# A change to a kernel

A Trainium2 kernel in raw Bass. Each change is traced through the code before it is run; then its result is given, and at the end why.

## The inputs

From the reference program:

~~~python
kernel_name = 'mk_conv_preact_d2_conv_nhwc256_9af07e'
~~~

The reference program's inputs, by name, type and shape:

~~~text
x: float32 [16, 112, 112, 256]
L0_conv_kernel: float32 [3, 3, 256, 1]
L1_conv_ca_w1: float32 [16, 256]
L1_conv_ca_w2: float32 [256, 16]
L1_conv_lsa_w: float32 [7, 7, 2, 1]
L1_conv_A: float32 [1, 16]
L1_conv_d_w: float32 [1, 1]
L1_conv_d_b: float32 [1]
L1_conv_B_w: float32 [16, 1]
L1_conv_B_b: float32 [16]
L1_conv_C_w: float32 [16, 1]
L1_conv_C_b: float32 [16]
L1_conv_bn_gamma: float32 [256]
L1_conv_bn_beta: float32 [256]
~~~

## The kernel

This version passes the check below. Parts that the changes do not touch are left out, as marked.

~~~python
import concourse.bass as bass
from concourse import mybir
from contextlib import ExitStack
def binary_conv_then_gated_ssm_block(
    nc: bass.Bass,
    x_d: bass.AP,
    conv_k_d: bass.AP,
    w1_d: bass.AP,
    w2_d: bass.AP,
    lsa_d: bass.AP,
    A_d: bass.AP,
    d_w_d: bass.AP,
# ... lines 13 to 20 left out
):
# ... lines 22 to 27 left out
    P = 128
    NB, H, W, C = x_d.shape
    HW = H * W
    NJ = C // P
    GS = C // 32
    RS = 16
    NS = H // RS
    SP = RS * W
    NT = SP // P
    TG = NT // 2
    TP = TG * P
    RT = TP // W
    HB = RT // 2 * W
    NTILE = NS * NJ * 2
# ... lines 42 to 48 left out
    NRED = w1_d.shape[2]
# ... lines 50 to 55 left out
    assert HB * 2 == TP and NT % 2 == 0 and NB % GI == 0
# ... lines 57 to 62 left out
    with ctx:
# ... lines 64 to 72 left out
        xm = [stage[:, 3 * SP + b * TP:3 * SP + (b + 1) * TP] for b in range(2)]
# ... lines 74 to 81 left out
        SQ = TP // 4
        srow = [hsum[:, SP // 2 + b * 2 * SQ:SP // 2 + (b + 1) * 2 * SQ].rearrange("p (a n) -> p a n", a=2)
                for b in range(2)]
        scratch = sb("scratch", [P, 4 * TP], fp16)
        packed, low_p = ([scratch[:, (2 * k + b) * TP:(2 * k + b + 1) * TP] for b in range(2)] for k in range(2))
# ... lines 87 to 91 left out
        groups = sb("groups", [P, P])
        over_c = sb("over_c", [P, 32])
        lowsum_p = sb("lowsum_p", [P, NJ, NS])
        ones3 = sb("ones3", [3, P], bf16)
        w1 = sb("w1", [P, NJ, NRED])
        w2 = sb("w2", [NRED, C])
        xsum_p = sb("xsum_p", [P, NJ, 2 * NS])
        x1max_p = sb("x1max_p", [P, NJ, 2 * NS])
        x1sq_p = sb("x1sq_p", [P, NJ, NS])
        xsum = sb("xsum", [P, NJ])
        mean0 = sb("mean0", [P, NJ])
        nmean0 = sb("nmean0", [P, NJ])
        st = sb("st", [P, 16, NJ])
        fc_in = sb("fc_in", [P, NJ, 2])
        hid2 = sb("hid2", [NRED, 2])
        hid = sb("hid", [NRED, 1])
        cur = sb("cur", [P, 2, NJ])
        gbias = sb("gbias", [P, NJ])
        par = sb("par", [P, NB, 2 * NJ])
        bnsum = sb("bnsum", [P, NB, 2 * NJ])
        pmax = sb("pmax", [P, 2 * NS, TG])
        gammas = sb("gammas", [P, NJ])
        betas = sb("betas", [P, NJ])
        psum = pb("psum", [P, 8 * 512])
        bank = [psum[:, b * 1024:(b + 1) * 1024] for b in range(4)]
# ... lines 117 to 127 stand in the diff
            return t[:, j, s * SP:(s + 1) * SP]
        NU = H2 // RT
        assert NU == NS and NTILE == 4 * NU and NU >= 4
        def unit_px(u, part):
            p0 = part * H2 * W + u * TP
            return p0, p0 + TP
        def unit_part(j, u, part):
            p0, p1 = unit_px(u, part)
            return xt[:, j, p0:p1]
        def unit(j, u):
            return xt[:, j, :].rearrange("p (a n) -> p a n", a=2)[:, :, u * TP:(u + 1) * TP]
        def banks(t, n):
            return t.rearrange("p (b n) -> p b n", n=512)[:, :, 0:n]
        class Steps:
            def __init__(self, eng, done, base):
                self.eng, self.done, self.base, self.n = eng, done, base, 0
            def __call__(self, ins):
                ins.then_inc(self.done, 1)
                self.n += 1
                self.eng.wait_ge(self.done, self.base + self.n)
        holds = sem("holds")
        def hold(eng, done, value):
            eng.wait_ge(done, value)
            eng.sem_inc(holds, 1)
        scol = sb("scol", [P, 6])
# ... lines 153 to 163 left out
        evacuated = sem("evacuated")
# ... lines 165 to 169 left out
        unpack_in = sem("unpack_in")
# ... lines 171 to 174 left out
        stored = [sem(f"stored{u}") for u in range(NU)]
        sums_made = sem("sums_made")
        st_made = sem("st_made")
        st_steps = sem("st_steps")
        var_made = sem("var_made")
        ln_made = sem("ln_made")
        rstd_made = sem("rstd_made")
        fc_in_made = sem("fc_in_made")
        hid_made = sem("hid_made")
        hid_in = sem("hid_in")
        gate_made = sem("gate_made")
        gexp_in = sem("gexp_in")
        gexp_made = sem("gexp_made")
        gate_in = sem("gate_in")
        g_in = [sem(f"g_in{b}") for b in range(4)]
        gated = sem("gated")
        maxed = sem("maxed")
        sum_out = [sem(f"sum_out{b}") for b in range(2)]
        max_turned = sem("max_turned")
        reduced = sem("reduced")
        summed = sem("summed")
        averaged = sem("averaged")
        feats_out = sem("feats_out")
        SIGN_STEPS = 2 * NJ + NJ * NU
        ST1, ST2, ST3, ST5, ST6 = 7, 6, 8, 1, 6
# ... lines 200 to 205 stand in the diff
            @block.sync
            def _(sp):
                def load_x(i, p):
                    p0, p1 = unit_px(p // 2, p % 2)
                    sp.dma_start(xin[p % 3], x_strips[i, p0:p1, :].rearrange("(p t) c -> p t c", t=TG)
                                 ).then_inc(x_in[p % 3], 16)
                def load_next_x(i, p):
                    sp.wait_ge(turned, i * NTILE + 2 * (p - 3) + 2)
                    load_x(i, p)
                def load_g(i, c):
                    sp.dma_start(xg[c % 4], x1_d[i, :, :, c * TP:(c + 1) * TP].rearrange("j c n -> c j n")
                                 ).then_inc(g_in[c % 4], 16)
                def load_next_g(i, c):
                    sp.wait_ge(maxed, i * NP + c - 3)
                    sp.wait_ge(summed, i * NP + c - 3)
                    load_g(i, c)
                def store(i, u):
                    sp.wait_ge(added, i * NTILE + 4 * (u + 1))
                    for part in range(2):
                        p0, p1 = unit_px(u, part)
                        sp.dma_start(x1_d[i, :, :, p0:p1].rearrange("j c n -> c j n"),
                                     xt[:, :, p0:p1]).then_inc(stored[u], 16)
                def sums_out(i, s):
                    sp.wait_ge(averaged, i * NP + 2 * s + 2)
                    sp.dma_start(feat_d[0, i, s * SP:(s + 1) * SP].rearrange("(a q n) -> q a n", a=2, q=4),
                                 srow[s % 2][0:P:32, :, :]).then_inc(sum_out[s % 2], 16)
                def max_out(i):
                    sp.wait_ge(reduced, i * NRED_STEPS + NRED_STEPS)
                    sp.dma_start(feat_d[1, i, :].rearrange("(s p t) -> p s t", s=2 * NS, p=P),
                                 pmax[:, :, :]).then_inc(feats_out, 16)
                for dst, src in ((kraw, conv_k_d), (w1, w1_d), (w2, w2_d), (gammas, gamma_d), (betas, beta_d)):
                    sp.dma_start(dst[:], src).then_inc(params_in, 16)
                for p in range(3):
                    load_x(0, p)
                for p in range(3, NP):
                    load_next_x(0, p)
                for src, col in ((A_d[0, :], 0), (B_w_d[:, 0], 1), (B_b_d, 2), (C_w_d[:, 0], 3), (C_b_d, 4)):
                    for i in range(GI):
                        sp.dma_start(scol[i * NST:(i + 1) * NST, col:col + 1],
                                     src.rearrange("(n o) -> n o", o=1)).then_inc(p2_params, 16)
                for src, col in ((d_w_d[0, :], 0), (d_b_d, 1)):
# ... lines 247 to 284 stand in the diff
                for u in range(NU):
                    sp.wait_ge(stored[u], 32 * NB)
                sp.wait_ge(feats_out, 16 * NB + 1)
                for b in range(2):
                    sp.wait_ge(sum_out[b], NB * 16 * turns(b, 2, NS) + 1)
            @block.gpsimd
            def _(pool):
                steps = Steps(pool, consts_made, 0)
                steps(nc.gpsimd.memset(ident[:, :], 0.0))
                steps(nc.gpsimd.affine_select(out=ident[:, :], in_=ident[:, :], compare_op=ALU.not_equal, fill=1.0,
                                              base=0, pattern=[[-1, P]], channel_multiplier=1))
                steps(nc.gpsimd.memset(groups[:, :], 1.0))
                view = groups[:, :].rearrange("p (g c) -> p g c", c=GS)
                steps(nc.gpsimd.affine_select(out=view, in_=view, compare_op=ALU.is_ge, fill=0.0,
                                              base=0, pattern=[[-GS, P // GS], [0, GS]], channel_multiplier=1))
                steps(nc.gpsimd.affine_select(out=view, in_=view, compare_op=ALU.is_ge, fill=0.0,
                                              base=GS - 1, pattern=[[GS, P // GS], [0, GS]], channel_multiplier=-1))
                steps(nc.gpsimd.memset(ones3[:, :], 1.0))
                steps(nc.gpsimd.memset(signs_raw[:, :], HALF))
                steps(nc.gpsimd.memset(over_c[:, :], 1.0 / C))
            @block.scalar
            def _(act):
                nc.scalar.preload_act_table_set("natural_log_exp_and_others")
                for b in range(2):
                    act.sem_inc(sum_out[b], 1)
                def evacuate(i, n, reuse):
                    u, part, j = n // 4, n // 2 % 2, n % 2
                    if reuse and n % 4 == 0:
                        act.wait_ge(stored[u], i * 32)
# ... lines 314 to 320 stand in the diff
                    u, j = divmod(k, NJ)
                    act.wait_ge(convolved, i * (NU * NJ) + k + 1)
                    if not (first and k < 2):
                        act.wait_ge(added, i * NTILE + 2 * k - 2)
                    nc.scalar.activation(packed[k % 2].rearrange("p (b n) -> p b n", b=2),
                                         banks(turn[k % 2], HB), ACT.Identity, bias=border[:, j:j + 1],
                                         accum_out=packsum_p[:, j, u:u + 1]).then_inc(unpack_in, 1)
                def square(i, u, j, first):
                    act.wait_ge(added, i * NTILE + 4 * (u + 1))
                    if not (first and u == 0 and j == 0):
                        act.wait_ge(squared, i * (NU * NJ) + u * NJ + j)
                    nc.scalar.activation(squares.rearrange("p (a n) -> p a n", a=2), unit(j, u),
                                         ACT.Square, bias=nmean0[:, j:j + 1],
                                         accum_out=x1sq_p[:, j, u:u + 1]).then_inc(squared, 1)
                def inverse_deviation(i):
                    act.wait_ge(var_made, i + 1)
                    nc.scalar.activation(st[:, 6, :], st[:, 5, :], ACT.Ln).then_inc(ln_made, 1)
                    act.wait_ge(ln_made, i + 1)
                    nc.scalar.activation(st[:, 7, :], st[:, 6, :], ACT.Exp, scale=-0.5).then_inc(rstd_made, 1)
                def hidden(i):
                    act.wait_ge(hid_made, i + 1)
                    nc.scalar.activation(hid2[:, :], hid_ps, ACT.Relu, accum_out=hid[:, 0:1]).then_inc(hid_in, 1)
                def gate_exp(i):
                    act.wait_ge(gexp_in, i + 1)
                    nc.scalar.activation(st[:, 12, :], st[:, 11, :], ACT.Exp).then_inc(gexp_made, 1)
                def apply_gate(i, c, resident=False):
                    b = c % 4
                    if c == 0:
                        act.wait_ge(gate_in, i + 1)
                    if resident and c >= 4:
                        act.wait_ge(maxed, i * NP + c - 3)
                        act.wait_ge(summed, i * NP + c - 3)
                    if not resident:
                        act.wait_ge(g_in[b], i * (16 * turns(b, 4, NP)) + 16 * (c // 4 + 1))
                    for j in range(NJ):
                        src = xt[:, j, c * TP:(c + 1) * TP] if resident else xg[b][:, j, :]
                        ins = nc.scalar.activation(xg[b][:, j, :], src, ACT.Identity, bias=gbias[:, j:j + 1],
                                                   scale=cur[:, 1, j:j + 1])
                    ins.then_inc(gated, 1)
                def average(i, c):
                    s, b = c // 2, c // 2 % 2
# ... lines 362 to 420 stand in the diff
                    apply_gate(NB - 1, c, True)
                    if c >= 1:
                        average(NB - 1, c - 1)
                average(NB - 1, NP - 1)
            @block.vector
            def _(dve):
                dve.wait_ge(params_in, 80)
                dve.wait_ge(consts_made, 8)
                steps = Steps(dve, taps_made, 0)
                steps(nc.vector.tensor_scalar(kval[:, :, :], kraw[:, :, :], 0.0, 4.0, ALU.is_ge, ALU.mult))
                steps(nc.vector.tensor_scalar(kval[:, :, :], kval[:, :, :], -2.0, None, ALU.add))
                steps(nc.vector.tensor_reduce(border[:, :], kval[:, :, :], AX, ALU.add))
                steps(nc.vector.tensor_scalar(border[:, :], border[:, :], -HALF, None, ALU.mult))
                for j in range(NJ):
                    for t in range(9):
                        steps(nc.vector.tensor_scalar(taps[:, j, t, :], ident[:, :], kval[:, j, t:t + 1], None, ALU.mult))
                def sums_of_x(i):
                    dve.wait_ge(evacuated, i * NTILE + NTILE)
                    nc.vector.tensor_reduce(xsum[:, :], xsum_p[:, :, :], AX, ALU.add).then_inc(xsum_made, 1)
                def mean_of_x(i):
                    steps = Steps(dve, mean_steps, i * 2)
                    dve.wait_ge(grp_made, i + 1)
                    steps(nc.vector.tensor_scalar(mean0[:, :], grp_ps, 1.0 / (GS * HW), None, ALU.mult))
                    steps(nc.vector.tensor_scalar(nmean0[:, :], mean0[:, :], -1.0, None, ALU.mult))
                def compare(dst, rows_of, j, op1, v):
# ... lines 446 to 465 left out
                def add_convolution(i, u, j):
                    k = 2 * u + j
                    b = k % 2
                    base = i * (3 * NU * NJ) + 3 * k
                    dve.wait_ge(unpack_in, i * (NU * NJ) + k + 1)
# ... lines 471 to 483 left out
                def image_sums(i):
                    steps = Steps(dve, st_steps, i * ST_STEPS)
                    dve.wait_ge(added, i * NTILE + NTILE)
# ... lines 487 to 489 left out
                    dve.wait_ge(unpack_steps, i * (3 * NU * NJ) + 3 * NU * NJ)
# ... lines 491 to 521 left out
                def gate_argument(i):
                    steps = Steps(dve, st_steps, i * ST_STEPS + ST1 + ST2 + ST3)
                    dve.wait_ge(gate_made, i + 1)
                    steps(nc.vector.tensor_scalar(st[:, 11, :], gate_ps, -1.0, 80.0, ALU.mult, ALU.min))
# ... lines 526 to 530 left out
                    steps(nc.vector.tensor_scalar(st[:, 13, :], st[:, 12, :], 1.0, None, ALU.add))
                    steps(nc.vector.reciprocal(st[:, 14, :], st[:, 13, :]))
                    steps(nc.vector.tensor_tensor(cur[:, 1, :], rs, st[:, 14, :], ALU.mult))
                    steps(nc.vector.tensor_scalar(cur[:, 0, :], m1, -1.0, None, ALU.mult))
                    steps(nc.vector.tensor_copy(par[:, bass.ds(i, 1), :],
                                                cur[:, :, :].rearrange("p (o a) j -> p o (a j)", o=1)))
                    steps(nc.vector.tensor_tensor(gbias[:, :], cur[:, 0, :], cur[:, 1, :], ALU.mult))
                    dve.sem_inc(gate_in, 1)
                    assert steps.n == ST6
                def max_halves(i, c):
                    dve.wait_ge(gated, i * NP + c + 1)
                    if c >= 2:
                        dve.wait_ge(max_turned, i * NRED_STEPS + 2 * (c - 1))
                    nc.vector.tensor_tensor(xm[c % 2], xg[c % 4][:, 0, :], xg[c % 4][:, 1, :], ALU.max
                                            ).then_inc(maxed, 1)
                def reduce_blocks(i, c):
                    if c == 0:
                        dve.wait_ge(feats_out, i * 16 + 1)
                    for q in range(2):
                        t0, t1 = 4 * q, min(4 * q + 4, TG)
                        dve.wait_ge(max_turned, i * NRED_STEPS + 2 * c + q + 1)
                        nc.vector.tensor_reduce(pmax[:, c, t0:t1],
                                                max_ps[q][:, 0:(t1 - t0) * P].rearrange("p (t c) -> p t c", c=P),
                                                AX, ALU.max).then_inc(reduced, 1)
                sums_of_x(0)
# ... lines 556 to 602 stand in the diff
                for c in range(NP):
                    if c + 1 < NP:
                        max_halves(NB - 1, c + 1)
                    reduce_blocks(NB - 1, c)
            @block.tensor
            def _(pe):
                pe.wait_ge(consts_made, 8)
                def turn_tile(i, n, first=False):
                    p, j = divmod(n, 2)
# ... lines 612 to 629 stand in the diff
                def hidden(i):
                    pe.wait_ge(fc_in_made, i + 1)
                    for j in range(NJ):
                        ins = nc.tensor.matmul(hid_ps, w1[:, j, :], fc_in[:, j, :], start=j == 0, stop=j == NJ - 1)
                    ins.then_inc(hid_made, 1)
                def gate(i):
                    pe.wait_ge(hid_in, i + 1)
                    for j in range(NJ):
                        ins = nc.tensor.matmul(gate_ps[:, j:j + 1], w2[:, j * P:(j + 1) * P], hid[:, :],
                                               start=True, stop=True)
                    ins.then_inc(gate_made, 1)
                def channel_sums(i, c):
# ... lines 642 to 648 stand in the diff
                def blocks_back(i, c):
                    pe.wait_ge(maxed, i * NP + c + 1)
                    for q in range(2):
                        if c >= 1:
                            pe.wait_ge(reduced, i * NRED_STEPS + 2 * c + q - 1)
                        for t in range(4 * q, min(4 * q + 4, TG)):
                            ins = nc.tensor.transpose(max_ps[q][:, (t - 4 * q) * P:(t - 4 * q + 1) * P],
                                                      xm[c % 2].rearrange("c (p t) -> c t p", t=TG)[:, t, :],
                                                      ident[:, :])
                        ins.then_inc(max_turned, 1)
                for n in range(NTILE):
# ... lines 660 to 676 stand in the diff
                                r = u * RT + b * (RT // 2) + dh
                                moving = signs[:, j, r:r + RT // 2, dw:dw + W]
# ... lines 679 to 732 stand in the diff
        def piece(k, n=SP, parts=P):
            return flat[0:parts, k * SP:k * SP + n]
        NQ = NB * NPQ
        assert NQ <= SP and NB * W <= SP
        pix = [piece(k, NQ) for k in range(5)]
        scan_in = [[piece(3 * b + k, TC) for k in range(3)] for b in range(2)]
        decay, bm, hs = ([piece(k + b, TC) for b in range(2)] for k in (6, 8, 10))
        cm = [stage[:, 3 * SP:4 * SP], hsum]
        yrow = [piece(12, TC, GI), piece(13, TC, GI)]
        carry = sb("carry", [P, 1])
        bands = stage[0:H, 0:KS * 2 * H].rearrange(
            "p (d k h) -> p d k h", d=KS, k=2)
        WQ = W + KS - 1
        fpad = [xc[k][0:H, :, :].rearrange("p j n -> p (j n)")[:, 0:NB * WQ].rearrange("p (b w) -> p b w", w=WQ)
                for k in range(2)]
        s_out, y_in = (signs_raw[0:H, 2 * k * SP:2 * (k + 1) * SP].bitcast(fp32)[:, 0:NB * W] for k in range(2))
        assert NB * WQ <= NJ * SP
        split = stage[0:H, SP:3 * SP].bitcast(bf16)[:, 0:3 * NB * W].rearrange(
            "p (k n) -> p k n", k=3)
        p2_consts = sem("p2_consts")
        feat_in = sem("feat_in")
        pads_made = sem("pads_made")
        conv_in = sem("conv_in")
        delta_steps = sem("delta_steps")
# ... lines 757 to 778 left out
        IB = max(1, 512 // W)
        NSB = -(-NB // IB)
        with nc.Block() as block:
# ... lines 782 to 785 left out
            def evac_y(act, n):
# ... lines 787 to 789 left out
                nc.scalar.activation(yrow[n % 2].rearrange("p (b n) -> p b n", b=4),
                                     y_ps, ACT.Identity).then_inc(y_evac, 1)
            @block.sync
            def _(sp):
# ... lines 794 to 804 left out
                for g in range(NGRP):
                    for c in range(NCH):
# ... lines 807 to 810 left out
                        for k, src in ((0, feat_d[0]), (1, ssm_d[0]), (2, ssm_d[1])):
                            rows = src[g * GI:(g + 1) * GI, c * TC:(c + 1) * TC].rearrange("i (o t) -> i o t", o=1)
# ... lines 813 to 827 left out
            def _(pool):
# ... lines 829 to 838 left out
                for n in range(NGRP * NCH):
# ... lines 840 to 843 left out
                    R = GI * NST
# ... lines 845 to 849 left out
            def _(act):
# ... lines 851 to 854 left out
                R = GI * NST
# ... lines 856 to 876 left out
            def _(dve):
# ... lines 878 to 899 left out
                for dh in range(KS):
                    for m in range(2 * KS):
                        dw, k = divmod(m, 2)
                        n, at = dh * 2 * KS + m, (dh * KS + dw) * 2 + k
                        if dh == 0:
                            ins = nc.vector.tensor_scalar(bands[:, dw, k, :], shifts[:, 0:H], lsa[:, at:at + 1],
                                                          None, ALU.mult)
                        else:
                            dve.wait_ge(band_steps, n - 2 * KS + 1)
                            ins = nc.vector.scalar_tensor_tensor(
                                bands[:, dw, k, :], shifts[:, dh:dh + H], lsa[:, at:at + 1], bands[:, dw, k, :],
                                ALU.mult, ALU.add)
                        ins.then_inc(band_steps, 1)
                R = GI * NST
# ... lines 914 to 937 left out
            def _(pe):
                def convolve(b):
                    k = min(IB, NB - b * IB)
                    out = s_bank[b // 2][0:H, (b % 2) * 512:(b % 2) * 512 + k * W]
                    for dw in range(KS):
                        for f in range(2):
                            last = nc.tensor.matmul(out, bands[:, dw, f, :], fpad[f][:, b * IB:b * IB + k, dw:dw + W],
                                                    start=dw == 0 and f == 0, stop=dw == KS - 1 and f == 1)
                    last.then_inc(s_made, 1)
                pe.wait_ge(band_steps, KS * 2 * KS)
                pe.wait_ge(conv_in, 16 * 2)
                R = GI * NST
                for n in range(NGRP * NCH):
# ... lines 951 to 953 left out
                    for q in range(4):
                        last = nc.tensor.matmul(y_ps[:, q, :], states[0:R, :],
                                                hs[n % 2][0:R, q * (TC // 4):(q + 1) * (TC // 4)],
                                                start=True, stop=True)
                    last.then_inc(y_made, 1)
# ... lines 959 to 971 left out
        def broadcast_gate(dst, s):
            for b in range(4):
                last = nc.tensor.matmul(dst[:, b, :], ones3[:, :],
                                        gate_rows[:, s * SP + b * BW:s * SP + (b + 1) * BW], start=True, stop=True)
            return last
# ... lines 977 to 995 left out
        with nc.Block() as block:
            @block.sync
            def _(sp):
                for s in range(NS):
                    load_slot(sp, arrived3, 0, s)
                def step(it, more):
                    for n in range(NN):
                        if n < NS or more:
                            sp.wait_ge(u_made3, it * (2 * NN) + 2 * (n + 1) + U3)
                            load_slot(sp, arrived3, it * 2 + n // NS + 1, n % NS)
                if NIT > 1:
                    with sp.Fori(0, NIT - 1) as it:
# ... lines 1008 to 1010 left out
            def _(pe):
                with pe.Fori(0, NIT) as it:
# ... lines 1013 to 1017 left out
            def _(act):
                act.sem_inc(squared3, Q3)
                with act.Fori(0, NIT) as it:
# ... lines 1021 to 1031 left out
            def _(dve):
                dve.sem_inc(u_made3, U3)
                with dve.Fori(0, NIT) as it:
# ... lines 1035 to 1096 left out
        with nc.Block() as block:
            @block.sync
            def _(sp):
                for s in range(NS):
                    sp.sem_inc(arrived4[s], 32)
                def step(it, more):
                    for n in range(NN):
                        h, s = divmod(n, NS)
                        sp.wait_ge(staged, it * (NN * TG) + (n + 1) * TG + E4)
                        sp.dma_start(out_strips[place(it, h), s * SP:(s + 1) * SP, :].rearrange("(p t) c -> p t c", t=NT),
                                     outs[n % 2][:, :, :]).then_inc(written[n % 2], 16)
                        if n < NS or more:
                            load_slot(sp, arrived4, place(it, h + 1), s)
                step(0, True)
                if NIT > 2:
                    with sp.Fori(1, NIT - 1) as it:
# ... lines 1113 to 1117 left out
            def _(pe):
# ... lines 1119 to 1125 left out
                def step(it, more):
                    for n in range(NN):
                        if n + 2 < NN or more:
                            spread(it, n + 2)
                        pe.wait_ge(x2_made, it * (2 * NN) + 2 * (n + 1) + X4)
                        for k in range(TG):
                            if k != 3:
                                pe.wait_ge(staged, it * (NN * TG) + n * TG + (k if k > 3 else k + 1))
                            for v in range(2):
                                for j in range(NJ):
                                    block_in = slots[n % NS][:, j, :].rearrange("c (p t) -> c t p", t=NT)[:, 2 * k + v, :]
                                    last = nc.tensor.transpose(
                                        out_ps[k % 4][:, v * C + j * P:v * C + (j + 1) * P], block_in, ident[:, :])
                            last.then_inc(turned4, 1)
                step(0, True)
                if NIT > 2:
                    with pe.Fori(1, NIT - 1) as it:
# ... lines 1143 to 1145 left out
            def _(act):
# ... lines 1147 to 1157 left out
                def step(it, more):
                    for n in range(NN):
                        if n + 1 < NN or more:
                            relu(it, n + 1)
                        act.wait_ge(written[n % 2], it * (16 * NS) + 16 * (n // 2) + W4)
                        for k in range(TG):
                            act.wait_ge(turned4, it * (NN * TG) + n * TG + k + 1)
                            nc.scalar.activation(outs[n % 2][:, 2 * k:2 * k + 2, :].rearrange("p t c -> p (t c)"),
                                                 out_ps[k % 4], ACT.Identity).then_inc(staged, 1)
                step(0, True)
                if NIT > 2:
                    with act.Fori(1, NIT - 1) as it:
# ... lines 1170 to 1172 left out
            def _(dve):
# ... lines 1174 to 1188 left out
                def step(it, more):
                    for n in range(NN):
                        if n + 1 < NN or more:
# ... lines 1192 to 1198 left out
                if NIT > 2:
                    with dve.Fori(1, NIT - 1) as it:
# ... lines 1201 to 1233 left out
~~~

## The check

Each version is built for the chip and then run in the instruction-level simulator with its race detector on. The run must end, and the outputs must be finite and agree with the reference within bounds. A version can fail by a data race, a semaphore race, a deadlock, NaN or inf, wrong values, a read of memory that it has not written, or a refusal by the build. The simulator fills memory that was never written with NaN and refuses most reads of bytes that still belong to an earlier tile.

## Change 1, to the kernel above

~~~diff
--- before.py
+++ after.py
@@ -117,11 +117,10 @@
         turn = bank[0:2]
         tile_ps = bank[2]
         max_ps = [bank[3][:, 0:512], bank[3][:, 512:1024]]
-        sum_ps = [turn[b][:, 0:SQ] for b in range(2)]
         grp_ps = tile_ps[:, 1008:1008 + NJ]
         st_ps = tile_ps[:, 1000:1000 + 2 * NJ]
-        hid_ps = max_ps[0][0:NRED, 144:146]
-        gate_ps = max_ps[0][:, 152:152 + NJ]
+        hid_ps = tile_ps[0:NRED, 960:962]
+        gate_ps = tile_ps[:, 980:980 + NJ]
         x_strips = x_d.rearrange("b h w c -> b (h w) c")
         out_strips = out_d.rearrange("b h w c -> b (h w) c")
         def strip(t, j, s):
@@ -200,6 +199,10 @@
         ST_STEPS = ST1 + ST2 + ST3 + ST5 + ST6
         NP = 2 * NU
         NRED_STEPS = 2 * NP
+        def sum_ps(c):
+            return (tile_ps if c >= 11 else turn[0 if c >= 9 else c % 2])[:, 0:SQ]
+        def turned_ps(n):
+            return turn[1] if n >= 4 * (NU - 2) and n % 2 else tile_ps
         def turns(b, ring, n):
             return (n + ring - 1 - b) // ring
         with nc.Block() as block:
@@ -247,38 +250,40 @@
                     sp.dma_start(dcol[:, col:col + 1],
                                  src.rearrange("(n o) -> n o", o=1).broadcast_to([P, 1])).then_inc(p2_params, 16)
                 sp.dma_start(lsa[:, :], lsa_d.broadcast_to([H, KS * KS * 2])).then_inc(lsa_in, 16)
-                def image(i, first, last):
-                    if not last:
+                def image(i):
+                    more, channels = i + 1 < NB, i >= 1
+                    if more:
                         sp.wait_ge(turned, i * NTILE + NTILE)
                         for p in range(3):
                             load_x(i + 1, p)
-                    if not first:
+                    if i >= 2:
+                        sums_out(i - 2, NS - 1)
+                        max_out(i - 2)
+                    if channels:
                         for u in range(NU):
                             sp.wait_ge(stored[u], i * 32)
                         for c in range(4):
                             load_g(i - 1, c)
                     for h in range(NP):
-                        if h % 2 and h >= 3:
+                        if h >= 2 and h % 2 == 0:
                             store(i, h // 2 - 1)
-                        if h >= 4 and not last:
+                        if h >= 4 and more:
                             load_next_x(i + 1, h - 1)
-                        if h >= 5 and not first:
+                        if h >= 5 and channels:
                             load_next_g(i - 1, h - 1)
-                        if h >= 6 and h % 2 == 0 and not first:
+                        if h >= 6 and h % 2 == 0 and channels:
                             sums_out(i - 1, (h - 6) // 2)
-                    if not first:
-                        load_next_g(i - 1, NP - 1)
-                    if not last:
+                    if more:
                         load_next_x(i + 1, NP - 1)
                     store(i, NU - 1)
-                    if not first:
-                        for s in range(4, NS):
-                            sums_out(i - 1, s)
-                        max_out(i - 1)
-                image(0, True, False)
-                with sp.Fori(1, NB - 1) as i:
-                    image(i, False, False)
-                image(NB - 1, False, True)
+                    if channels:
+                        load_next_g(i - 1, NP - 1)
+                        sums_out(i - 1, 4)
+                        sums_out(i - 1, 5)
+                for i in range(NB):
+                    image(i)
+                sums_out(NB - 2, NS - 1)
+                max_out(NB - 2)
                 for s in range(NS):
                     sums_out(NB - 1, s)
                 max_out(NB - 1)
@@ -314,7 +319,7 @@
                         act.wait_ge(squared, i * (NU * NJ) - NU * NJ + NJ * (u + 1))
                     act.wait_ge(turned, i * NTILE + n + 1)
                     dst = unit_part(j, u, part).rearrange("c (p t) -> c p t", t=TG)
-                    src = tile_ps[:, 0:TP].rearrange("c (t p) -> c p t", t=TG)
+                    src = turned_ps(n)[:, 0:TP].rearrange("c (t p) -> c p t", t=TG)
                     nc.scalar.activation(dst, src, ACT.Identity,
                                          accum_out=xsum_p[:, j, 2 * u + part:2 * u + part + 1]).then_inc(evacuated, 1)
                 def pack(i, k, first):
@@ -362,59 +367,55 @@
                     act.wait_ge(summed, i * NP + c + 1)
                     if c % 2 == 0:
                         act.wait_ge(sum_out[b], i * (16 * turns(b, 2, NS)) + 16 * (s // 2) + 1)
-                    nc.scalar.activation(srow[b][:, c % 2, :], sum_ps[c % 2], ACT.Identity).then_inc(averaged, 1)
+                    nc.scalar.activation(srow[b][:, c % 2, :], sum_ps(c), ACT.Identity).then_inc(averaged, 1)
                 for n in range(NTILE):
                     evacuate(0, n, False)
-                def image(i, first, last):
+                def image(i):
+                    first, more, channels = i == 0, i + 1 < NB, i >= 1
                     for h in range(NP):
                         u, j = divmod(h, NJ)
-                        if h >= 4 and not last:
+                        if h >= 4 and more:
                             evacuate(i + 1, 2 * (h - 4), True)
                         pack(i, h, first)
-                        if h >= 5 and not first:
+                        if h >= 5 and channels:
                             average(i - 1, h - 5)
-                        if h >= 4 and not last:
+                        if h >= 4 and more:
                             evacuate(i + 1, 2 * (h - 4) + 1, True)
+                        if h < 2 and i >= 2:
+                            average(i - 2, NP - 2 + h)
+                        if h == 0 and channels:
+                            hidden(i - 1)
                         if u >= 1:
                             square(i, u - 1, j, first)
-                        if h == 0 and not first:
-                            hidden(i - 1)
-                        if h == 1 and not first:
+                        if h == 1 and channels:
                             gate_exp(i - 1)
-                        if h >= 3 and not first:
+                        if h >= 3 and channels:
                             apply_gate(i - 1, h - 3)
                     def evacuate_next(n):
-                        if not last:
+                        if more:
                             evacuate(i + 1, 4 * (NU - 2) + n, True)
-                    def average_last(c):
-                        if not first:
-                            average(i - 1, c)
-                    def apply_gate_last(c):
-                        if not first:
-                            apply_gate(i - 1, c)
                     evacuate_next(0)
-                    average_last(9)
-                    apply_gate_last(11)
                     evacuate_next(1)
+                    if channels:
+                        average(i - 1, 9)
                     evacuate_next(2)
-                    average_last(10)
-                    apply_gate_last(12)
+                    evacuate_next(3)
+                    if channels:
+                        average(i - 1, 10)
                     for j in range(NJ):
                         square(i, NU - 1, j, first)
-                    evacuate_next(3)
-                    evacuate_next(4)
-                    average_last(11)
-                    apply_gate_last(13)
-                    evacuate_next(5)
-                    evacuate_next(6)
-                    average_last(12)
-                    evacuate_next(7)
-                    average_last(13)
+                    for n in range(4, 8):
+                        evacuate_next(n)
+                    if channels:
+                        apply_gate(i - 1, 11)
+                        average(i - 1, 11)
+                        apply_gate(i - 1, 12)
+                        apply_gate(i - 1, 13)
                     inverse_deviation(i)
-                image(0, True, False)
-                with act.Fori(1, NB - 1) as i:
-                    image(i, False, False)
-                image(NB - 1, False, True)
+                for i in range(NB):
+                    image(i)
+                average(NB - 2, NP - 2)
+                average(NB - 2, NP - 1)
                 hidden(NB - 1)
                 gate_exp(NB - 1)
                 for c in range(NP):
@@ -556,47 +557,44 @@
                 mean_of_x(0)
                 for h in range(4):
                     make_signs(0, h // 2, h % 2)
-                def image(i, first, last):
+                def channels_last(i, c):
+                    max_halves(i, c)
+                    reduce_blocks(i, c)
+                def image(i):
+                    more, channels = i + 1 < NB, i >= 1
                     for h in range(NP):
                         u, j = divmod(h, NJ)
                         if u + 2 < NU:
                             make_signs(i, u + 2, j)
-                        if h >= 4 and not first:
+                        if h >= 4 and channels:
                             max_halves(i - 1, h - 4)
-                        if h >= 5 and not first:
+                        if h >= 5 and channels:
                             reduce_blocks(i - 1, h - 5)
                         add_convolution(i, u, j)
-                        if h == 0 and not first:
+                        if h == 0 and channels:
                             gate_argument(i - 1)
-                        if h == 1 and not first:
+                        if h == 1 and channels:
                             image_gate(i - 1)
-                    if not first:
+                    if channels:
                         max_halves(i - 1, 10)
                         reduce_blocks(i - 1, 9)
-                        max_halves(i - 1, 11)
                         reduce_blocks(i - 1, 10)
                     image_sums(i)
-                    if not first:
-                        max_halves(i - 1, 12)
-                        reduce_blocks(i - 1, 11)
-                    if not last:
+                    if more:
                         sums_of_x(i + 1)
-                    if not first:
-                        max_halves(i - 1, 13)
-                        reduce_blocks(i - 1, 12)
-                    if not last:
                         mean_of_x(i + 1)
                         for h in range(4):
                             make_signs(i + 1, h // 2, h % 2)
                     image_variance(i)
-                    if not first:
-                        reduce_blocks(i - 1, 13)
+                    if channels:
+                        channels_last(i - 1, 11)
                     attention_inputs(i)
+                    if channels:
+                        channels_last(i - 1, 12)
+                        channels_last(i - 1, 13)
                 dve.sem_inc(feats_out, 1)
-                image(0, True, False)
-                with dve.Fori(1, NB - 1) as i:
-                    image(i, False, False)
-                image(NB - 1, False, True)
+                for i in range(NB):
+                    image(i)
                 gate_argument(NB - 1)
                 image_gate(NB - 1)
                 max_halves(NB - 1, 0)
@@ -612,18 +610,20 @@
                     b = p % 3
                     if j == 0:
                         pe.wait_ge(x_in[b], i * (16 * turns(b, 3, NP)) + 16 * (p // 3 + 1))
-                    if not first:
+                    if n > 4 * (NU - 2):
+                        pe.wait_ge(evacuated, i * NTILE + n - 1)
+                    elif not first:
                         pe.wait_ge(evacuated, i * NTILE + n)
                     for t in range(TG):
-                        ins = nc.tensor.transpose(tile_ps[:, t * P:(t + 1) * P],
+                        ins = nc.tensor.transpose(turned_ps(n)[:, t * P:(t + 1) * P],
                                                   xin[b][:, t, j * P:(j + 1) * P], ident[:, :])
                     ins.then_inc(turned, 1)
                 def group_sums(i):
                     pe.wait_ge(xsum_made, i + 1)
                     nc.tensor.matmul(grp_ps, groups[:, :], xsum[:, :], start=True, stop=True).then_inc(grp_made, 1)
-                def stat_sums(i, last):
+                def stat_sums(i, more):
                     pe.wait_ge(sums_made, i + 1)
-                    if not last:
+                    if more:
                         pe.wait_ge(xsum_made, i + 2)
                     nc.tensor.matmul(st_ps, groups[:, :], st[:, 0:2, :].rearrange("p a j -> p (a j)"),
                                      start=True, stop=True).then_inc(st_made, 1)
@@ -642,7 +642,7 @@
                     pe.wait_ge(gated, i * NP + c + 1)
                     for j in range(NJ):
                         for q in range(4):
-                            ins = nc.tensor.matmul(sum_ps[c % 2][32 * q:32 * (q + 1), :], over_c[:, :],
+                            ins = nc.tensor.matmul(sum_ps(c)[32 * q:32 * (q + 1), :], over_c[:, :],
                                                    xg[c % 4][:, j, q * SQ:(q + 1) * SQ],
                                                    start=j == 0, stop=j == NJ - 1)
                     ins.then_inc(summed, 1)
@@ -660,17 +660,26 @@
                     turn_tile(0, n, n == 0)
                 group_sums(0)
                 pe.wait_ge(taps_made, 4 + 9 * NJ)
-                def image(i, first, last):
+                def channels_late(i, c):
+                    pe.wait_ge(averaged, i * NP + c)
+                    channel_sums(i, c)
+                    blocks_back(i, c)
+                def image(i):
+                    first, more, channels = i == 0, i + 1 < NB, i >= 1
                     for h in range(NP):
                         u, j = divmod(h, NJ)
                         n = 2 * (h - 4)
                         pe.wait_ge(signs_made, i * NP + 2 * min(u + 1, NU - 1) + j + 1)
                         if not (first and h < 2):
                             pe.wait_ge(unpack_in, i * NP + h - 1)
-                        if h >= 6 and not first:
+                        if h == 0 and i >= 2:
+                            pe.wait_ge(averaged, (i - 2) * NP + 11)
+                        if h == 4 and i >= 2:
+                            pe.wait_ge(averaged, (i - 2) * NP + NP)
+                        if h >= 6 and channels:
                             pe.wait_ge(averaged, (i - 1) * NP + h - 5)
                         for t in range(9):
-                            if t == 5 and h >= 4 and not last:
+                            if t == 5 and h >= 4 and more:
                                 turn_tile(i + 1, n)
                             dh, dw = divmod(t, 3)
                             for b in range(2):
@@ -679,54 +688,50 @@
                                 ins = nc.tensor.matmul(turn[h % 2][:, b * 512:b * 512 + HB], taps[:, j, t, :],
                                                        moving, start=t == 0, stop=t == 8)
                         ins.then_inc(convolved, 1)
-                        if h == 0 and not first:
-                            hidden(i - 1)
-                        if h == 1 and not first:
-                            gate(i - 1)
-                        if h >= 5 and not first:
+                        if h == 0:
+                            if i >= 2:
+                                channels_late(i - 2, NP - 2)
+                            if channels:
+                                hidden(i - 1)
+                        if h == 1:
+                            if channels:
+                                gate(i - 1)
+                            if i >= 2:
+                                channels_late(i - 2, NP - 1)
+                        if h >= 5 and channels:
                             pe.wait_ge(unpack_in, i * NP + h)
                             channel_sums(i - 1, h - 5)
                             blocks_back(i - 1, h - 5)
-                        if h >= 4 and not last:
+                        if h >= 4 and more:
                             turn_tile(i + 1, n + 1)
                     def turn_next(n):
-                        if not last:
+                        if more:
                             turn_tile(i + 1, 4 * (NU - 2) + n)
-                    def channels_last(c):
-                        if not first:
-                            if c == 9:
-                                pe.wait_ge(unpack_in, i * NP + NP)
-                            else:
-                                pe.wait_ge(averaged, (i - 1) * NP + c - 1)
-                            channel_sums(i - 1, c)
-                            blocks_back(i - 1, c)
-                    turn_next(0)
-                    channels_last(9)
-                    turn_next(1)
+                    if channels or more:
+                        turn_next(0)
+                        pe.wait_ge(unpack_in, i * NP + NP)
+                        turn_next(1)
+                    if channels:
+                        channels_late(i - 1, 9)
                     turn_next(2)
-                    channels_last(10)
                     turn_next(3)
-                    turn_next(4)
-                    channels_last(11)
-                    turn_next(5)
-                    turn_next(6)
-                    channels_last(12)
-                    turn_next(7)
-                    stat_sums(i, last)
-                    if not last:
+                    if channels:
+                        channels_late(i - 1, 10)
+                    for n in range(4, 8):
+                        turn_next(n)
+                    stat_sums(i, more)
+                    if more:
                         group_sums(i + 1)
-                    channels_last(13)
-                    if not first:
-                        pe.wait_ge(averaged, i * NP)
-                image(0, True, False)
-                with pe.Fori(1, NB - 1) as i:
-                    image(i, False, False)
-                image(NB - 1, False, True)
+                    if channels:
+                        channels_late(i - 1, 11)
+                for i in range(NB):
+                    image(i)
+                channels_late(NB - 2, NP - 2)
+                channels_late(NB - 2, NP - 1)
                 hidden(NB - 1)
                 gate(NB - 1)
                 for c in range(NP):
-                    if c >= 2:
-                        pe.wait_ge(averaged, (NB - 1) * NP + c - 1)
+                    pe.wait_ge(averaged, (NB - 1) * NP + (c if c >= 10 else c - 1))
                     channel_sums(NB - 1, c)
                     blocks_back(NB - 1, c)
         flat = xt[:, :, :].rearrange("p j n -> p (j n)")
~~~

### Trace

1. Hunks in order.
 - Names: `sum_ps` list dropped; `hid_ps`, `gate_ps` move from `max_ps[0]` to `tile_ps` columns 960 and 980.
 - New `sum_ps(c)` and `turned_ps(n)`.
 - SP: `Fori` becomes a Python loop; `store`, `load_next_g`, `sums_out`, `max_out` move; slot 6 of an image's sums goes out one image later.
 - ACT: `evacuate` reads `turned_ps(n)`; `average` reads `sum_ps(c)`; channels 12 and 13 are averaged one image later; tail gains two averages.
 - DVE: `channels_last` for c = 11, 12, 13.
 - PE: `turn_tile` waits one tile earlier for n > 20; `channels_late`; new `averaged` waits; tail wait changes.

2. Sizes. The old code's channel indices up to 13 and `range(4, NS)`, with NP = 2·NU and NU = NS, give NU = 7, NP = 14, H = 112. With W = 112: SP = 1792, TP = 896, TG = 7, SQ = 224, HB = 448. With NJ = 2, NTILE = 28. Physical banks: `turn[0]` 0–1, `turn[1]` 2–3, `tile_ps` 4–5, `max_ps` 6 and 7.

3. `hid_ps` and `gate_ps`: columns 960–981 lie beyond the tile's 896, in bank 5, and miss `st_ps` (1000–1003) and `grp_ps` (1008–1009). The Trainium skill's PSUM page says two engines on one bank and quadrant collide even at different columns. Can PE's `hidden(i-1)` meet a DVE read of `st_ps` or `grp_ps`? It waits `fc_in_made`, made by `attention_inputs(i-1)`, after `mean_of_x(i)` and `image_variance(i-1)` on DVE. Can `turn_tile(i+1, 0)` at h = 4 meet the read of `gate_ps`? The convolution at h = 4 waits `signs_made` at i·14+7, whose seventh sign tile is made at DVE h = 2, after `gate_argument` at h = 0. Gate's write waits `hid_in`, so ACT's read of `hid_ps` is done. These close.

4. `turned_ps`: n = 20 goes to `tile_ps`, 21 to `turn[1]`, 22 to `tile_ps`. Tile 21 waits `evacuated` base+20, and its `turn[1]` is free: `pe.wait_ge(unpack_in, i * NP + NP)` covers pack 13, and h = 13 waited `averaged` (i-1)·14+8, covering channel 7. Tile 22 waits 21, so tile 20 is out; tile 23 waits 22, so tile 21 is out. The alternation holds through n = 27.

5. In-image channels. c = 8 writes `turn[0]` at h = 13. `channels_late(i-1, 9)` also writes `turn[0]` but first waits `averaged` base+9, so average 8 has finished. c = 10 waits base+10. c = 11 uses bank 4 after `stat_sums`; where another image follows, `xsum_made` there shows that every tile is out. c = 12 and 13 wait base+12 and base+13. The next image's h = 0 waits `averaged` (i-2)·14+11 before `turn[0]` is reused, and h = 4 waits all 14 before tiles return to bank 4. All these close.

6. Deadlock over the deferred channels? DVE ends image i with `channels_last(i-1, 12)`, whose `reduce_blocks` waits for PE's `blocks_back` in image i+1. PE h = 0 there needs signs +3; four were made before, so the convolution issues. `channels_late(i-1, 12)` needs gated 13 and averaged 12, both from ACT's end of image i. DVE then proceeds to `max_halves` 13. ACT's `pack`, `average` 12 and `hidden` let PE reach `gate` and c = 13. No cycle appears.

7. SP and xg: `load_g(i-1, 0..3)` carries no `maxed` or `summed` wait. Channels 12 and 13 of i-2 occupied slots 0 and 1. `sums_out(i-2, NS-1)` waits averaged 14, which follows summed 14; `max_out(i-2)` waits all 28 reductions, which follow maxed 14. The slots are free. `load_next_g(i-1, 13)` waits maxed and summed 10, already supplied. Store u = 0 at h = 2 waits added 4, and `evacuate(i+1, 0)` waits its completion. `average(i-1, 12)` needs the third `sum_out[0]` transfer, `sums_out(i-1, 4)`, issued at the end of image i. Closed.

8. `gbias` and `cur`: `image_gate(i)` rewrites them on DVE after `max_halves(i-1, 13)` waited gated 14, so ACT has read them. Closed.

9. The tail on PE: `pe.wait_ge(averaged, (NB - 1) * NP + (c if c >= 10 else c - 1))`. With base = (NB-1)·14:
 - c = 0: base-1; `turn[0]`, last used by NB-2's channel 10, averaged. 
 - c = 1: base; `turn[1]`. 
 - c = 2: base+1; average 0 is done, `turn[0]` free.
 - c = 8: base+7; average 6 is done, `turn[0]` free.
 - c = 9: base+8, so averages 0–7 are done. `sum_ps(9)` takes `turn[0 if c >= 9 else c % 2]`, which is `turn[0]`, and `sum_ps(8)` is `turn[0]` too.
 - c = 10: base+10; average 9 is done.
 Is average 8 ordered before `channel_sums(NB-1, 9)` by anything else?

10. Other waits met before that write. `channel_sums` has `gated` base+10, which is `apply_gate(9)`. ACT's tail runs `apply_gate(NB - 1, c, True)` and then `average(NB - 1, c - 1)`: apply 8, average 7, apply 9, average 8. Gated 10 therefore comes before average 8 is issued. `blocks_back(8)` waits maxed 9 and reduced up to 2·8, both DVE counts from `gated` and `max_turned`; none follow average 8. `apply_gate(9)` waits maxed and summed at base+7 − 1 + 0, that is c−3 = 6; it does not involve average 8 either.

11. Correction to step 10: the value is base + 6 simply. The conclusion stands. ACT's average 8 waits only `summed` base+9 and reads bank 0, `[128, 224]`, while PE's matmuls for c = 9 write the same bytes with start=True. Both become ready when apply 9 ends, with no semaphore between them. PE's own program order protects only its writes. It is a read against an overwrite, and by the PSUM page a bank collision if they overlap in time.

12. Remaining tail. c = 11 to 13 wait base+c on bank 4, in order. The DVE tail handles `max_ps` with its own counts, untouched by this. `hidden` and `gate` use bank 5 after the deferred channels and follow `fc_in_made` and `hid_in`.

13. Weighing. The steady-state rotation is consistently guarded and no cycle was found. The tail has one missing count: c = 9 changed bank from `turn[1]` to `turn[0]`, but its wait stayed at c−1, while the new condition begins at 10. The pair is unordered on every schedule, and ACT and PE are released by the same event, so the detector should report it before any value comparison. The forecast is a data race on PSUM bank 0 between average 8 and channel sums 9 of the last image.

Verdict before the run: it fails with a data race (chance of passing: 4 in 100).

### Result

The version failed with a data race.

~~~text
PsumBankConflict: PSUM bank conflict (core 0): PE WRITE(psum) and the earlier Activation READ(psum) both use PSUM bank 0, partitions 0-31, and nothing orders them: the earlier instruction is Activation instruction #1619 and engine PE is only synchronized with Activation instructions through #1618.
Prior Instruction I-5557 : ACT Activation wait:S[sum_out0]>=993 out=[dt.float32@hsum_set+896:[[1792, 128], [1, 224]]] in=[dt.float32@psum_set:[[4096, 128], [1, 224]], 0, 1, 0] func=ActivationFunctionType.Identity  update:S[averaged]++1
Current Instruction I-24629 :  PE Matmult wait:S[gated]>=220 out=[dt.float32@psum_set:[[4096, 32], [1, 224]]] in=[dt.float32@xc0_set+1792:[[3584, 128], [1, 224]], dt.float32@over_c_set:[[32, 128], [1, 32]]] start_tensor_calc=True stop_tensor_calc=False tile_size=(128, 32) tile_position=(0, 0) 
~~~

## Trying a fix

Steps 9 to 11 found this: Activation #1619, with `sum_out0` >= 993, is average 8, and the PE write at `gated` >= 220 is channel 9, both in bank 0. A repair must supply base+9 on `averaged`; lowering the tail's threshold to 9 does so and keeps the new rotation.

~~~diff
--- before.py
+++ after.py
@@ -732,5 +732,5 @@
                 gate(NB - 1)
                 for c in range(NP):
-                    pe.wait_ge(averaged, (NB - 1) * NP + (c if c >= 10 else c - 1))
+                    pe.wait_ge(averaged, (NB - 1) * NP + (c if c >= 9 else c - 1))
                     channel_sums(NB - 1, c)
                     blocks_back(NB - 1, c)
~~~

At c = 9 PE now waits until averages 0 to 8 have finished, so bank 0 is free. Average 8 needs only channel sums 8 and the third transfer of `sum_out[0]`, both issued independently of channel 9, so no cycle arises. The counts of the other channels stay as they were. The remaining risk is a later fault in the tail or in the next phase, or a left-out line that the run had not reached; the printed waits suggest none. Chance of passing: 87 in 100.

The patched version passed the check.

The pass confirms that channel 9's new count orders PE's write after average 8 in the tail; the patched version was not run on a chip. The patch cures the fault; `blocks_back(NB - 1, 9)`, which follows the wait on PE, is now held until average 8 has finished as well. The forecast's "A repair must supply base+9 on `averaged`" is too strict: giving the tail's channel 9 a bank that average 8 does not read, such as `turn[1]`, would also remove the conflict. In the forecast, "the third transfer of `sum_out[0]`" is false: at c = 8 the wait is for the second of that image, `sums_out(NB - 1, 2)`.

## Why change 1 failed

A write that reuses a bank and quadrant of PSUM has to be ordered after another engine's last read there, and for channel 9 in the tail that reader follows from `sum_ps(c)`, not from a fixed lag. Before the change channel 9 used `turn[1]`, last read by average 7, so a lag of two channels sufficed.

A chip would be exposed too. The PSUM page says a PE write and a ScalarE read on one bank and quadrant at the same time raise `PSUM_COLLISION`, with wrong data, and the matmul could overwrite the sums first. Not run.

The trace in hindsight. Step 9 decided it by setting base+8 against the shared bank; steps 10 and 11 ruled out another order.



Step 11: "ACT's average 8 waits only `summed` base+9" is false: c = 8 is even, so it also waits on `sum_out[0]`.

Steps 11 and 13: "Both become ready when apply 9 ends" and "released by the same event" are false for that reason: average 8 can remain blocked by the `sums_out` transfer after apply 9 has ended.

The result confirms SP = 1792 and SQ = 224 from step 2. The patched version's pass agrees with the closed rotation and deadlock doubts.

To carry over. When a change breaks the alternation of a ring of PSUM banks, recompute for every index which earlier instructions last used the bank, and check the order at each copy of the loop, including the tail, against them.
